# A change to a kernel

A Trainium2 kernel in Tile for eight cores. Each change is traced through the code before it is run; then its result is given, and at the end why.

## The inputs

From the reference program:

~~~python
kernel_name = 'mk_macaron_d1_jaxref_r8_4f45bb'
~~~

The reference program's inputs, by name, type and shape, before any split over the cores:

~~~text
L0_attn_x: bfloat16 [8, 1024, 128]
L0_attn_time_decay: bfloat16 [128]
L0_attn_time_first: bfloat16 [128]
L0_attn_time_mix_k: bfloat16 [1, 1, 128]
L0_attn_time_mix_v: bfloat16 [1, 1, 128]
L0_attn_time_mix_r: bfloat16 [1, 1, 128]
L0_attn_Wk: bfloat16 [128, 128]
L0_attn_Wv: bfloat16 [128, 128]
L0_attn_Wr: bfloat16 [128, 128]
L0_attn_Wo: bfloat16 [128, 128]
L0_ffn_Wq: bfloat16 [128, 512]
L0_ffn_Wkv: bfloat16 [128, 1024]
L0_ffn_Ws: bfloat16 [128, 8]
L0_ffn_Wo: bfloat16 [8, 64, 128]
L0_ffn_bo: bfloat16 [8, 128]
~~~

## The kernel

This version passes the check below.

~~~python
from concourse import bass, mybir
F32 = mybir.dt.float32
BF = mybir.dt.bfloat16
ACT = mybir.ActivationFunctionType
ALU = mybir.AluOpType
LN_S = 5.545177444479562
def input_shard_spec():
    return {"L0_attn_x": (("core_a", "core_b", "hbm"), None, None)}
class K:
    def __init__(self, tc, ins, outs, pools):
        self.tc, self.nc, self.ins, self.outs = tc, tc.nc, ins, outs
        self.const, self.work, self.big, self.psS, self.psA, self.psO = pools
        self.uid = 0
    def aux(self, shape, dtype=F32):
        self.uid += 1
        return self.psA.tile(list(shape), dtype, name="aux%d" % self.uid, tag="aux")
    def tmp(self, shape, dtype, tag, bufs=2):
        self.uid += 1
        return self.work.tile(list(shape), dtype, name="%s_%d" % (tag, self.uid), tag=tag, bufs=bufs)
    def setup(self):
        nc, ins, const = self.nc, self.ins, self.const
        P, G = "L0_attn_", "L0_ffn_"
        nc.scalar.preload_act_table_set("natural_log_exp_and_others")
        self.x0 = const.tile([128, 4, 2, 128], BF, name="x0")
        xv = ins[P + "x"][0].rearrange("(w p b) c -> p w b c", w=4, b=2)
        nc.sync.dma_start(out=self.x0[:, 0:1], in_=xv[:, 0:1])
        self.wkv = const.tile([128, 1024], BF, name="wkv")
        self.wq = const.tile([128, 512], BF, name="wq")
        self.ws = const.tile([128, 8], BF, name="ws")
        nc.scalar.dma_start(out=self.wq[:], in_=ins[G + "Wq"][:, :])
        nc.sync.dma_start(out=self.x0[:, 1:4], in_=xv[:, 1:4])
        nc.scalar.dma_start(out=self.wkv[:], in_=ins[G + "Wkv"][:, :])
        nc.sync.dma_start(out=self.ws[:], in_=ins[G + "Ws"][:, :])
        self.ident = const.tile([128, 128], BF, name="ident")
        nc.gpsimd.memset(self.ident[:], 0.0)
        nc.gpsimd.affine_select(
            out=self.ident[:], in_=self.ident[:], compare_op=ALU.not_equal, fill=1.0, base=0,
            pattern=[[-1, 128]], channel_multiplier=1)
        self.epsb = const.tile([128, 1], F32, name="epsb")
        nc.gpsimd.memset(self.epsb[:], 1e-5)
        self.tie = const.tile([128, 8, 2], F32, name="tie")
        nc.gpsimd.iota(self.tie[:], pattern=[[-1, 8], [0, 2]], base=0, channel_multiplier=0,
                       allow_small_or_imprecise_dtypes=True)
        nc.gpsimd.tensor_scalar(out=self.tie[:], in0=self.tie[:], scalar1=2.0 ** -21, scalar2=0.0, op0=ALU.mult, op1=ALU.add)
        self.ltri = const.tile([128, 128], BF, name="ltri")
        nc.gpsimd.memset(self.ltri[:], 0.0)
        nc.gpsimd.affine_select(
            out=self.ltri[:], in_=self.ltri[:], compare_op=ALU.is_ge, fill=1.0, base=0,
            pattern=[[-1, 128]], channel_multiplier=1)
        self.ones = const.tile([128, 128], BF, name="ones")
        nc.gpsimd.memset(self.ones[:], 1.0)
        self.iota2 = const.tile([128, 128, 2], BF, name="iota2")
        nc.gpsimd.iota(self.iota2[:], pattern=[[1, 128], [0, 2]], base=0, channel_multiplier=0,
                       allow_small_or_imprecise_dtypes=True)
        self.iotap = const.tile([128, 1], F32, name="iotap")
        nc.gpsimd.iota(self.iotap[:], pattern=[[0, 1]], base=0, channel_multiplier=1,
                       allow_small_or_imprecise_dtypes=True)
        self.vaug = [self.big.tile([128, 8, 8, 65], BF, name="vaug%d" % f) for f in range(2)]
        for v in self.vaug:
            nc.gpsimd.memset(v[:, :, :, 64:65], 1.0)
        self.lnsb = const.tile([128, 1], F32, name="lnsb")
        nc.gpsimd.memset(self.lnsb[:], -LN_S)
        self.xnt2 = self.big.tile([128, 1025], BF, name="xnt2")
        nc.gpsimd.memset(self.xnt2[:, 0:1], 0.0)
        self.aa = self.big.tile([128, 1025], F32, name="aa")
        self.bb = self.big.tile([128, 1025], F32, name="bb")
        nc.gpsimd.memset(self.aa[:, 0:1], 0.0)
        nc.gpsimd.memset(self.bb[:, 0:1], 0.0)
    def setup_m(self):
        nc, const = self.nc, self.const
        wT = const.tile([128, 2, 4, 128], BF, name="wT")
        for a, w in enumerate((self.wq, self.wkv)):
            pt = self.aux((128, 4, 128), BF)
            for hp in range(4):
                nc.tensor.transpose(pt[:, hp, :], w[:, hp * 128:hp * 128 + 128], self.ident[:])
            (nc.scalar.copy if a else nc.vector.tensor_copy)(wT[:, a], pt[:])
        self.M = const.tile([128, 2, 4, 128], BF, name="M")
        pm = self.psS.tile([128, 2, 4, 128], F32, name="pm", tag="S")
        for hp in range(4):
            for hb in range(2):
                s = slice(64 * hb, 64 * hb + 64)
                nc.tensor.matmul(pm[:, hb, hp, :], lhsT=wT[s, 0, hp, :], rhs=wT[s, 1, hp, :], start=True, stop=True)
        nc.scalar.copy(self.M[:], pm[:])
    def setup_late(self):
        nc, ins, const = self.nc, self.ins, self.const
        P, G = "L0_attn_", "L0_ffn_"
        self.wof = const.tile([128, 4, 128], BF, name="wof")
        nc.sync.dma_start(out=self.wof[:], in_=ins[G + "Wo"].rearrange("(a b) d e -> (b d) a e", b=2))
        boB = const.tile([16, 128], BF, name="boB")
        nc.sync.dma_start(out=boB[:], in_=ins[G + "bo"][:, :].unsqueeze(1).to_broadcast([8, 2, 128]))
        self.boblk = const.tile([16, 2, 128], BF, name="boblk")
        m2 = const.tile([16, 8, 2], F32, name="m2")
        nc.gpsimd.memset(m2[:], 0.0)
        nc.gpsimd.affine_select(
            out=m2[:], in_=m2[:], compare_op=ALU.not_equal, fill=1.0, base=0,
            pattern=[[-2, 8], [-1, 2]], channel_multiplier=1)
        sel2 = const.tile([16, 2], F32, name="sel2")
        nc.vector.tensor_reduce(out=sel2[:], in_=m2[:].rearrange("p h i -> p i h"), axis=mybir.AxisListType.X, op=ALU.add)
        for i in range(2):
            nc.gpsimd.tensor_scalar(out=self.boblk[:, i, :], in0=boB[:], scalar1=sel2[:, i:i + 1], scalar2=0.0,
                                    op0=ALU.mult, op1=ALU.add)
        def col(name, ap):
            raw = const.tile([128, 1], BF, name=name + "_b")
            nc.sync.dma_start(out=raw[:], in_=ap)
            t = const.tile([128, 1], F32, name=name)
            nc.gpsimd.tensor_copy(t[:], raw[:])
            return t
        td = col("td", ins[P + "time_decay"].rearrange("(p o) -> p o", o=1))
        self.u = col("tf", ins[P + "time_first"].rearrange("(p o) -> p o", o=1))
        mix = {n: col("mix" + n, ins[P + "time_mix_" + n].rearrange("a b (p o) -> p (a b o)", o=1)) for n in "kvr"}
        self.ew = const.tile([128, 1], F32, name="ew")
        nc.scalar.activation(self.ew[:], td[:], ACT.Exp)
        nc.scalar.activation(self.ew[:], self.ew[:], ACT.Exp, scale=-1.0)
        self.eu = const.tile([128, 1], F32, name="eu")
        nc.scalar.activation(self.eu[:], self.u[:], ACT.Exp)
        self.A, self.B = {}, {}
        pt = self.aux((128, 4, 128), BF)
        for k, (n, nm) in enumerate((("k", "Wk"), ("v", "Wv"), ("r", "Wr"), ("o", "Wo"))):
            raw = const.tile([128, 128], BF, name="raw" + n)
            nc.sync.dma_start(out=raw[:], in_=ins[P + nm][:, :])
            nc.tensor.transpose(pt[:, k, :], raw[:], self.ident[:])
        wt = const.tile([128, 4, 128], BF, name="wt")
        nc.vector.tensor_copy(wt[:], pt[:])
        self.wot = wt[:, 3, :]
        for k, n in enumerate("kvr"):
            om = const.tile([128, 1], F32, name="om" + n)
            nc.gpsimd.tensor_scalar(out=om[:], in0=mix[n][:], scalar1=-1.0, scalar2=1.0, op0=ALU.mult, op1=ALU.add)
            for d, s in ((self.A, mix[n]), (self.B, om)):
                d[n] = const.tile([128, 128], BF, name="AB%s%d" % (n, d is self.A))
                nc.gpsimd.tensor_scalar(out=d[n][:], in0=wt[:, k, :], scalar1=s[:], scalar2=0.0, op0=ALU.mult, op1=ALU.add)
    def layernorm(self, X, xn, w0, w1, engines):
        nc = self.nc
        V = nc.vector
        n = 2 * (w1 - w0)
        st = self.tmp([128, n, 6], F32, "st%d" % n)
        for k in range(n):
            V.bn_stats(st[:, k, :], X[:, w0 + k // 2, k % 2, :])
        sm, df, qq, rs, nb = (self.tmp([128, n], F32, t + str(n)) for t in ("sm", "df", "qq", "rs", "nb"))
        V.tensor_tensor(out=df[:], in0=st[:, :, 1], in1=st[:, :, 4], op=ALU.subtract)
        V.tensor_tensor(out=qq[:], in0=st[:, :, 2], in1=st[:, :, 5], op=ALU.add)
        V.tensor_tensor(out=df[:], in0=df[:], in1=df[:], op=ALU.mult)
        V.scalar_tensor_tensor(out=qq[:], in0=df[:], scalar=32.0, in1=qq[:], op0=ALU.mult, op1=ALU.add)
        nc.scalar.activation(rs[:], qq[:], ACT.Ln, bias=self.epsb[:], scale=1.0 / 128)
        nc.scalar.activation(rs[:], rs[:], ACT.Exp, scale=-0.5)
        V.tensor_tensor(out=sm[:], in0=st[:, :, 1], in1=st[:, :, 4], op=ALU.add)
        V.scalar_tensor_tensor(out=nb[:], in0=sm[:], scalar=-0.5, in1=rs[:], op0=ALU.mult, op1=ALU.mult)
        for k in range(n):
            o, i = xn[:, w0 + k // 2, k % 2, :], X[:, w0 + k // 2, k % 2, :]
            e = engines[k % len(engines)]
            if e == "A":
                nc.scalar.activation(o, i, ACT.Identity, bias=nb[:, k:k + 1], scale=rs[:, k:k + 1])
            else:
                (nc.vector if e == "V" else nc.gpsimd).tensor_scalar(
                    out=o, in0=i, scalar1=rs[:, k:k + 1], scalar2=nb[:, k:k + 1], op0=ALU.mult, op1=ALU.add)
    def transposed(self, xn, w):
        pt = self.aux((128, 2, 128), BF)
        for b in range(2):
            self.nc.tensor.transpose(pt[:, b, :], xn[:, w, b, :], self.ident[:])
        return pt
    def ffn_alloc(self, f):
        big = self.big
        s = type("F", (), {})()
        s.f = f
        s.xn = big.tile([128, 4, 2, 128], BF, name="xn%d" % f)
        s.xnT = big.tile([128, 4, 2, 128], BF, name="xnT%d" % f)
        s.v = self.vaug[f]
        s.scr = [self.nc.dram_tensor("scr%d_%d" % (f, w), [32, 128], BF) for w in range(4)]
        s.wpt, s.posB, s.wB, s.sel, s.G, s.selT, s.O = {}, {}, {}, {}, {}, {}, {}
        return s
    def ffn_tokens(self, s, w, vact):
        nc = self.nc
        V = nc.vector
        pt = self.transposed(s.xn, w)
        V.tensor_copy(s.xnT[:, w], pt[:])
        pl = self.aux((128, 2, 8))
        for b in range(2):
            nc.tensor.matmul(pl[:, b, :], lhsT=s.xnT[:, w, b, :], rhs=self.ws[:], start=True, stop=True)
        l = self.tmp([128, 8, 2], F32, "l")
        V.tensor_tensor(out=l[:], in0=pl[:].rearrange("p i h -> p h i"), in1=self.tie[:], op=ALU.add)
        top = self.tmp([128, 2, 8], F32, "top")
        for b in range(2):
            V.max(top[:, b, :], l[:, :, b])
        mask = self.tmp([128, 8, 2], BF, "mask")
        V.tensor_tensor(out=mask[:], in0=l[:], in1=top[:, :, 2].unsqueeze(1).to_broadcast([128, 8, 2]), op=ALU.is_ge)
        sg = self.tmp([128, 8, 2], F32, "sg")
        nc.scalar.activation(sg[:], l[:], ACT.Exp, scale=-1.0)
        pp = self.aux((128, 8, 2))
        nc.tensor.matmul(pp[:], lhsT=self.ltri[:], rhs=mask[:].rearrange("p h i -> p (h i)"), start=True, stop=False)
        nc.tensor.matmul(pp[:, :, 1], lhsT=self.ones[:], rhs=mask[:, :, 0], start=False, stop=True)
        wp = self.tmp([128, 2, 8, 2], BF, "wp")
        off = self.tmp([128, 8, 2], F32, "off")
        nc.gpsimd.tensor_scalar(out=off[:], in0=mask[:], scalar1=-256.0, scalar2=256.0, op0=ALU.mult, op1=ALU.add)
        V.tensor_tensor(out=wp[:, 1], in0=pp[:], in1=off[:], op=ALU.add)
        s.sel[w] = self.tmp([128, 8, 128, 2], BF, "sel", 2)
        V.tensor_tensor(
            out=s.sel[w][:], in0=self.iota2[:].unsqueeze(1).to_broadcast([128, 8, 128, 2]),
            in1=wp[:, 1].unsqueeze(2).to_broadcast([128, 8, 128, 2]), op=ALU.is_equal)
        V.tensor_scalar(out=sg[:], in0=sg[:], scalar1=1.0, scalar2=None, op0=ALU.add)
        V.reciprocal(sg[:], sg[:])
        V.scalar_tensor_tensor(out=wp[:, 0], in0=sg[:], scalar=0.5, in1=mask[:], op0=ALU.mult, op1=ALU.mult)
        pwt = self.aux((32, 128), BF)
        nc.tensor.transpose(pwt[:], wp[:].rearrange("p a h b -> p (a h b)"), self.ident[:])
        wpt = s.wpt[w] = self.tmp([32, 128], BF, "wpt", 5)
        V.tensor_copy(wpt[:], pwt[:])
        scr = s.scr[w]
        nc.sync.dma_start(out=scr[:, :], in_=wpt[:])
        s.posB[w] = self.tmp([128, 8, 256], BF, "posB", 3)
        nc.sync.dma_start(
            out=s.posB[w][:], in_=scr[16:32, :].rearrange("(o h b) t -> o h (b t)", o=1, h=8).to_broadcast([128, 8, 256]))
        s.wB[w] = self.tmp([128, 4, 256], BF, "wB", 3)
        for hb in range(2):
            nc.sync.dma_start(
                out=s.wB[w][64 * hb:64 * hb + 64],
                in_=scr[0:16, :].rearrange("(o a c b) t -> o c a (b t)", o=1, c=2, b=2)[:, hb].to_broadcast([64, 4, 256]))
        for b in range(2):
            pv = self.aux((128, 8, 64))
            nc.tensor.matmul(pv[:].rearrange("p h d -> p (h d)"), lhsT=s.xnT[:, w, b, :], rhs=self.wkv[:, 512:1024], start=True, stop=True)
            (nc.scalar.copy if vact[b] else V.tensor_copy)(s.v[:, 2 * w + b, :, 0:64], pv[:])
    def ffn_query(self, s, w):
        nc = self.nc
        xns = self.tmp([128, 8, 128], BF, "xns")
        Gs = s.G[w] = self.tmp([128, 8, 128], BF, "G")
        for a in range(2):
            px = self.aux((128, 4, 128))
            for b in range(2):
                nc.tensor.matmul(px[:], lhsT=s.xn[:, w, b, :], rhs=s.sel[w][:, 4 * a:4 * a + 4, :, b], start=(b == 0), stop=(b == 1))
            nc.vector.tensor_copy(xns[:, 4 * a:4 * a + 4], px[:])
        for a in range(2):
            pg = self.aux((128, 4, 128))
            for k in range(4):
                h = 4 * a + k
                nc.tensor.matmul(pg[:, k, :], lhsT=self.M[:, h % 2, h // 2, :], rhs=xns[:, h, :], start=True, stop=True)
            nc.scalar.copy(Gs[:, 4 * a:4 * a + 4], pg[:])
        s.selT[w] = self.tmp([128, 8, 256], BF, "selT")
        nc.vector.tensor_scalar(out=s.selT[w][:], in0=s.posB[w][:], scalar1=self.iotap[:], scalar2=None, op0=ALU.is_equal)
    def ffn_scores(self, s, w, j):
        nc = self.nc
        S = self.psS.tile([128, 2, 512], F32, name="S%d_%d_%d" % (s.f, w, j), tag="S")
        for a in range(2):
            nc.tensor.matmul(S[:, a, :], lhsT=s.xnT[:, j // 2, j % 2, :],
                             rhs=s.G[w][:, 4 * a:4 * a + 4].rearrange("p h t -> p (h t)"), start=True, stop=True)
        Pm = self.tmp([128, 8, 128], BF, "Pm", 3)
        nc.scalar.activation(Pm[:].rearrange("p (a h) t -> p a (h t)", a=2), S[:], ACT.Exp, scale=0.125)
        return Pm
    def ffn_values(self, s, w, j, Pm):
        if j == 0:
            s.O[w] = self.psO.tile([128, 2, 512], F32, name="O%d_%d" % (s.f, w), tag="O")
        for h in range(8):
            self.nc.tensor.matmul(s.O[w][:, h // 4, 65 * (h % 4):65 * (h % 4) + 65], lhsT=Pm[:, h, :], rhs=s.v[:, j, h, :],
                                  start=(j == 0 and h % 4 == 0), stop=(j == 7), skip_group_check=True)
    def ffn_finish(self, s, w, X, xout):
        nc = self.nc
        V = nc.vector
        O = s.O[w][:, :, 0:260].rearrange("p a (h d) -> p a h d", d=65)
        rc = self.tmp([128, 2, 4], F32, "rc")
        V.reciprocal(rc[:], O[:, :, :, 64])
        on = self.tmp([128, 2, 4, 64], BF, "on")
        V.tensor_tensor(out=on[:], in0=O[:, :, :, 0:64], in1=rc[:].unsqueeze(3).to_broadcast([128, 2, 4, 64]), op=ALU.mult)
        oT = self.tmp([128, 4, 256], BF, "oT")
        for a in range(2):
            pc = self.aux((128, 2, 256))
            for k in range(2):
                for hb in range(2):
                    h = 4 * a + 2 * k + hb
                    nc.tensor.matmul(pc[64 * hb:64 * hb + 64, k, :], lhsT=on[:, a, 2 * k + hb, :], rhs=s.selT[w][:, h, :], start=True, stop=True)
            V.tensor_tensor(out=oT[:, 2 * a:2 * a + 2], in0=pc[:], in1=s.wB[w][:, 2 * a:2 * a + 2], op=ALU.mult)
        py = self.aux((128, 2, 128))
        nc.tensor.matmul(py[:], lhsT=s.wpt[w][0:16, :], rhs=self.boblk[:], start=True, stop=False, skip_group_check=True)
        for b in range(2):
            for hp in range(4):
                nc.tensor.matmul(py[:, b, :], lhsT=oT[:, hp, 128 * b:128 * b + 128], rhs=self.wof[:, hp, :],
                                 start=False, stop=(hp == 3), skip_group_check=True)
        V.tensor_tensor(out=xout[:, w], in0=py[:], in1=X[:, w], op=ALU.add)
    def ffn_attention(self, s, X, xout, after):
        steps = [(w, j) for w in range(4) for j in range(8)]
        self.ffn_query(s, 0)
        Pm = {steps[0]: self.ffn_scores(s, 0, 0)}
        for k, (w, j) in enumerate(steps):
            if j == 2 and w + 1 < 4:
                self.ffn_query(s, w + 1)
            if k + 1 < len(steps):
                Pm[steps[k + 1]] = self.ffn_scores(s, *steps[k + 1])
            self.ffn_values(s, w, j, Pm.pop((w, j)))
            if j == 7:
                self.ffn_finish(s, w, X, xout)
                after(w)
    def rwkv(self, X, xn, xout, w):
        nc = self.nc
        V = nc.vector
        N = 256
        t0 = 256 * w
        xt = self.xnt2
        pt = self.transposed(xn, w)
        V.tensor_copy(xt[:, 1 + t0:1 + t0 + N].rearrange("c (p b) -> c b p", b=2), pt[:])
        pk, pr = self.aux((128, 2, N)), self.aux((128, N))
        for n, o in (("k", pk[:, 0, :]), ("v", pk[:, 1, :]), ("r", pr[:])):
            nc.tensor.matmul(o, lhsT=self.A[n][:], rhs=xt[:, 1 + t0:1 + t0 + N], start=True, stop=False)
            nc.tensor.matmul(o, lhsT=self.B[n][:], rhs=xt[:, t0:t0 + N], start=False, stop=True)
        E, Gk, er, Ev, Gv, den, num = (self.tmp([128, N], F32, t) for t in ("E", "Gk", "er", "Ev", "Gv", "den", "num"))
        nc.scalar.activation(E[:], pk[:, 0, :], ACT.Exp)
        V.tensor_tensor(out=Ev[:], in0=E[:], in1=pk[:, 1, :], op=ALU.mult)
        nc.scalar.activation(Gk[:], pk[:, 0, :], ACT.Exp, bias=self.u[:])
        nc.scalar.activation(er[:], pr[:], ACT.Exp, scale=-1.0)
        aa, bb = self.aa, self.bb
        for acc, d in ((bb, E), (aa, Ev)):
            V.tensor_tensor_scan(out=acc[:, 1 + t0:1 + t0 + N], data0=self.ew[:].to_broadcast([128, N]), data1=d[:],
                                 initial=acc[:, t0:t0 + 1] if w else 0.0, op0=ALU.mult, op1=ALU.add)
        nc.gpsimd.tensor_scalar(out=Gv[:], in0=Ev[:], scalar1=self.eu[:], scalar2=0.0, op0=ALU.mult, op1=ALU.add)
        nc.gpsimd.tensor_tensor(out=den[:], in0=Gk[:], in1=bb[:, t0:t0 + N], op=ALU.add)
        V.scalar_tensor_tensor(out=den[:], in0=er[:], scalar=1.0, in1=den[:], op0=ALU.add, op1=ALU.mult)
        nc.scalar.activation(den[:], den[:], ACT.Ln, scale=2.0 ** -8)
        nc.scalar.activation(den[:], den[:], ACT.Exp, scale=-1.0, bias=self.lnsb[:])
        nc.gpsimd.tensor_tensor(out=num[:], in0=Gv[:], in1=aa[:, t0:t0 + N], op=ALU.add)
        rw = self.tmp([128, N], BF, "rw")
        V.tensor_tensor(out=rw[:], in0=num[:], in1=den[:], op=ALU.mult)
        po = self.aux((128, 2, 128))
        rwv = rw[:].rearrange("c (p b) -> c b p", b=2)
        for b in range(2):
            nc.tensor.matmul(po[:, b, :], lhsT=rwv[:, b, :], rhs=self.wot, start=True, stop=True)
        V.tensor_tensor(out=xout[:, w], in0=po[:], in1=X[:, w], op=ALU.add)
    def run(self):
        nc, tc, big = self.nc, self.tc, self.big
        self.setup()
        shape = [128, 4, 2, 128]
        x1, x2 = big.tile(shape, F32, name="x1"), big.tile(shape, F32, name="x2")
        x3 = big.tile(shape, BF, name="x3")
        xnr = big.tile(shape, BF, name="xnr")
        f0, f1 = self.ffn_alloc(0), self.ffn_alloc(1)
        self.layernorm(self.x0, f0.xn, 0, 1, "VA")
        self.ffn_tokens(f0, 0, (1, 1))
        self.layernorm(self.x0, f0.xn, 1, 4, "VAPVAP")
        self.setup_m()
        for w in range(1, 4):
            self.ffn_tokens(f0, w, (1, 0))
        self.setup_late()
        def time_mix(w):
            self.layernorm(x1, xnr, w, w + 1, "P")
            self.rwkv(x1, xnr, x2, w)
            self.layernorm(x2, f1.xn, w, w + 1, "P")
            self.ffn_tokens(f1, w, (1, 0))
        self.ffn_attention(f0, self.x0, x1, lambda w: time_mix(w) if w < 3 else None)
        time_mix(3)
        every = big.tile([128, 4, 8, 256], BF, name="every")
        out = self.outs[0]
        with tc.collective(replica_groups=[list(range(8))], shared_outs=[every[:]], sems=4) as cc:
            def send(w):
                cc.remote_dma_broadcast_einops(every[:, w], x3[:, w].rearrange("p b c -> p (b c)"), remote_sem=cc.sems[w],
                                               repeat="R p f -> S p R f")
                cc.wait_inc(cc.sems[w], 16, acquire=[every[:, w]])
                ov = out.rearrange("r (w p b) c -> p w r (b c)", w=4, b=2)
                nc.sync.dma_start(out=ov[:, w], in_=every[:, w])
            self.ffn_attention(f1, x2, x3, send)
def kernel(tc, ins, outs):
    with (
        tc.sbuf_pool(name="const", bufs=1) as const,
        tc.sbuf_pool(name="work", bufs=1) as work,
        tc.sbuf_pool(name="big", bufs=1) as big,
        tc.psum_pool(name="psS", bufs=2) as psS,
        tc.psum_pool(name="psA", bufs=2) as psA,
        tc.psum_pool(name="psO", bufs=1) as psO,
    ):
        K(tc, ins, outs, (const, work, big, psS, psA, psO)).run()
~~~

## The check

Each version is built for the chip and then run in the instruction-level simulator with its race detector on. The run must end, and the outputs must be finite and agree with the reference within bounds. A version can fail by a data race, a semaphore race, a deadlock, NaN or inf, wrong values, a read of memory that it has not written, or a refusal by the build. The simulator fills memory that was never written with NaN and refuses most reads of bytes that still belong to an earlier tile. Tile gives a tile its slot at its first write; tiles of one tag take their slots in the order in which the code first writes them, while other ready work may be reordered; a deadlock over slots is found when the kernel is built.

## Change 1, to the kernel above

~~~diff
--- before.py
+++ after.py
@@ -20,17 +20,17 @@
     def setup(self):
         nc, ins, const = self.nc, self.ins, self.const
         P, G = "L0_attn_", "L0_ffn_"
-        nc.scalar.preload_act_table_set("natural_log_exp_and_others")
         self.x0 = const.tile([128, 4, 2, 128], BF, name="x0")
         xv = ins[P + "x"][0].rearrange("(w p b) c -> p w b c", w=4, b=2)
         nc.sync.dma_start(out=self.x0[:, 0:1], in_=xv[:, 0:1])
+        nc.sync.dma_start(out=self.x0[:, 1:4], in_=xv[:, 1:4])
         self.wkv = const.tile([128, 1024], BF, name="wkv")
         self.wq = const.tile([128, 512], BF, name="wq")
         self.ws = const.tile([128, 8], BF, name="ws")
+        nc.scalar.dma_start(out=self.ws[:], in_=ins[G + "Ws"][:, :])
         nc.scalar.dma_start(out=self.wq[:], in_=ins[G + "Wq"][:, :])
-        nc.sync.dma_start(out=self.x0[:, 1:4], in_=xv[:, 1:4])
         nc.scalar.dma_start(out=self.wkv[:], in_=ins[G + "Wkv"][:, :])
-        nc.sync.dma_start(out=self.ws[:], in_=ins[G + "Ws"][:, :])
+        nc.scalar.preload_act_table_set("natural_log_exp_and_others")
         self.ident = const.tile([128, 128], BF, name="ident")
         nc.gpsimd.memset(self.ident[:], 0.0)
         nc.gpsimd.affine_select(
@@ -73,7 +73,8 @@
             pt = self.aux((128, 4, 128), BF)
             for hp in range(4):
                 nc.tensor.transpose(pt[:, hp, :], w[:, hp * 128:hp * 128 + 128], self.ident[:])
-            (nc.scalar.copy if a else nc.vector.tensor_copy)(wT[:, a], pt[:])
+            nc.scalar.copy(wT[:, a], pt[:])
+            yield
         self.M = const.tile([128, 2, 4, 128], BF, name="M")
         pm = self.psS.tile([128, 2, 4, 128], F32, name="pm", tag="S")
         for hp in range(4):
@@ -81,6 +82,7 @@
                 s = slice(64 * hb, 64 * hb + 64)
                 nc.tensor.matmul(pm[:, hb, hp, :], lhsT=wT[s, 0, hp, :], rhs=wT[s, 1, hp, :], start=True, stop=True)
         nc.scalar.copy(self.M[:], pm[:])
+        yield
     def setup_late(self):
         nc, ins, const = self.nc, self.ins, self.const
         P, G = "L0_attn_", "L0_ffn_"
@@ -113,12 +115,14 @@
         nc.scalar.activation(self.ew[:], self.ew[:], ACT.Exp, scale=-1.0)
         self.eu = const.tile([128, 1], F32, name="eu")
         nc.scalar.activation(self.eu[:], self.u[:], ACT.Exp)
+        yield
         self.A, self.B = {}, {}
         pt = self.aux((128, 4, 128), BF)
         for k, (n, nm) in enumerate((("k", "Wk"), ("v", "Wv"), ("r", "Wr"), ("o", "Wo"))):
             raw = const.tile([128, 128], BF, name="raw" + n)
             nc.sync.dma_start(out=raw[:], in_=ins[P + nm][:, :])
             nc.tensor.transpose(pt[:, k, :], raw[:], self.ident[:])
+        yield
         wt = const.tile([128, 4, 128], BF, name="wt")
         nc.vector.tensor_copy(wt[:], pt[:])
         self.wot = wt[:, 3, :]
@@ -128,6 +132,7 @@
             for d, s in ((self.A, mix[n]), (self.B, om)):
                 d[n] = const.tile([128, 128], BF, name="AB%s%d" % (n, d is self.A))
                 nc.gpsimd.tensor_scalar(out=d[n][:], in0=wt[:, k, :], scalar1=s[:], scalar2=0.0, op0=ALU.mult, op1=ALU.add)
+            yield
     def layernorm(self, X, xn, w0, w1, engines):
         nc = self.nc
         V = nc.vector
@@ -138,11 +143,12 @@
         sm, df, qq, rs, nb = (self.tmp([128, n], F32, t + str(n)) for t in ("sm", "df", "qq", "rs", "nb"))
         V.tensor_tensor(out=df[:], in0=st[:, :, 1], in1=st[:, :, 4], op=ALU.subtract)
         V.tensor_tensor(out=qq[:], in0=st[:, :, 2], in1=st[:, :, 5], op=ALU.add)
+        V.tensor_tensor(out=sm[:], in0=st[:, :, 1], in1=st[:, :, 4], op=ALU.add)
         V.tensor_tensor(out=df[:], in0=df[:], in1=df[:], op=ALU.mult)
         V.scalar_tensor_tensor(out=qq[:], in0=df[:], scalar=32.0, in1=qq[:], op0=ALU.mult, op1=ALU.add)
         nc.scalar.activation(rs[:], qq[:], ACT.Ln, bias=self.epsb[:], scale=1.0 / 128)
         nc.scalar.activation(rs[:], rs[:], ACT.Exp, scale=-0.5)
-        V.tensor_tensor(out=sm[:], in0=st[:, :, 1], in1=st[:, :, 4], op=ALU.add)
+        yield
         V.scalar_tensor_tensor(out=nb[:], in0=sm[:], scalar=-0.5, in1=rs[:], op0=ALU.mult, op1=ALU.mult)
         for k in range(n):
             o, i = xn[:, w0 + k // 2, k % 2, :], X[:, w0 + k // 2, k % 2, :]
@@ -152,6 +158,7 @@
             else:
                 (nc.vector if e == "V" else nc.gpsimd).tensor_scalar(
                     out=o, in0=i, scalar1=rs[:, k:k + 1], scalar2=nb[:, k:k + 1], op0=ALU.mult, op1=ALU.add)
+        yield
     def transposed(self, xn, w):
         pt = self.aux((128, 2, 128), BF)
         for b in range(2):
@@ -165,13 +172,22 @@
         s.xnT = big.tile([128, 4, 2, 128], BF, name="xnT%d" % f)
         s.v = self.vaug[f]
         s.scr = [self.nc.dram_tensor("scr%d_%d" % (f, w), [32, 128], BF) for w in range(4)]
-        s.wpt, s.posB, s.wB, s.sel, s.G, s.selT, s.O = {}, {}, {}, {}, {}, {}, {}
+        s.wpt, s.posB, s.wB, s.sel, s.G, s.selT, s.O, s.P = {}, {}, {}, {}, {}, {}, {}, {}
         return s
-    def ffn_tokens(self, s, w, vact):
+    def ffn_keys(self, s, w):
+        pt = self.transposed(s.xn, w)
+        self.nc.vector.tensor_copy(s.xnT[:, w], pt[:])
+        yield
+    def ffn_v(self, s, w, vact):
+        nc = self.nc
+        for b in range(2):
+            pv = self.aux((128, 8, 64))
+            nc.tensor.matmul(pv[:].rearrange("p h d -> p (h d)"), lhsT=s.xnT[:, w, b, :], rhs=self.wkv[:, 512:1024], start=True, stop=True)
+            (nc.scalar.copy if vact[b] else nc.vector.tensor_copy)(s.v[:, 2 * w + b, :, 0:64], pv[:])
+            yield
+    def ffn_gate(self, s, w):
         nc = self.nc
         V = nc.vector
-        pt = self.transposed(s.xn, w)
-        V.tensor_copy(s.xnT[:, w], pt[:])
         pl = self.aux((128, 2, 8))
         for b in range(2):
             nc.tensor.matmul(pl[:, b, :], lhsT=s.xnT[:, w, b, :], rhs=self.ws[:], start=True, stop=True)
@@ -182,67 +198,72 @@
             V.max(top[:, b, :], l[:, :, b])
         mask = self.tmp([128, 8, 2], BF, "mask")
         V.tensor_tensor(out=mask[:], in0=l[:], in1=top[:, :, 2].unsqueeze(1).to_broadcast([128, 8, 2]), op=ALU.is_ge)
+        off = self.tmp([128, 8, 2], F32, "off")
+        V.tensor_scalar(out=off[:], in0=mask[:], scalar1=-256.0, scalar2=256.0, op0=ALU.mult, op1=ALU.add)
         sg = self.tmp([128, 8, 2], F32, "sg")
         nc.scalar.activation(sg[:], l[:], ACT.Exp, scale=-1.0)
+        yield
         pp = self.aux((128, 8, 2))
         nc.tensor.matmul(pp[:], lhsT=self.ltri[:], rhs=mask[:].rearrange("p h i -> p (h i)"), start=True, stop=False)
         nc.tensor.matmul(pp[:, :, 1], lhsT=self.ones[:], rhs=mask[:, :, 0], start=False, stop=True)
         wp = self.tmp([128, 2, 8, 2], BF, "wp")
-        off = self.tmp([128, 8, 2], F32, "off")
-        nc.gpsimd.tensor_scalar(out=off[:], in0=mask[:], scalar1=-256.0, scalar2=256.0, op0=ALU.mult, op1=ALU.add)
         V.tensor_tensor(out=wp[:, 1], in0=pp[:], in1=off[:], op=ALU.add)
         s.sel[w] = self.tmp([128, 8, 128, 2], BF, "sel", 2)
-        V.tensor_tensor(
-            out=s.sel[w][:], in0=self.iota2[:].unsqueeze(1).to_broadcast([128, 8, 128, 2]),
-            in1=wp[:, 1].unsqueeze(2).to_broadcast([128, 8, 128, 2]), op=ALU.is_equal)
+        for a in range(2):
+            V.tensor_tensor(
+                out=s.sel[w][:, 4 * a:4 * a + 4], in0=self.iota2[:].unsqueeze(1).to_broadcast([128, 4, 128, 2]),
+                in1=wp[:, 1, 4 * a:4 * a + 4].unsqueeze(2).to_broadcast([128, 4, 128, 2]), op=ALU.is_equal)
+        yield
         V.tensor_scalar(out=sg[:], in0=sg[:], scalar1=1.0, scalar2=None, op0=ALU.add)
         V.reciprocal(sg[:], sg[:])
         V.scalar_tensor_tensor(out=wp[:, 0], in0=sg[:], scalar=0.5, in1=mask[:], op0=ALU.mult, op1=ALU.mult)
+        yield
         pwt = self.aux((32, 128), BF)
         nc.tensor.transpose(pwt[:], wp[:].rearrange("p a h b -> p (a h b)"), self.ident[:])
         wpt = s.wpt[w] = self.tmp([32, 128], BF, "wpt", 5)
         V.tensor_copy(wpt[:], pwt[:])
         scr = s.scr[w]
         nc.sync.dma_start(out=scr[:, :], in_=wpt[:])
-        s.posB[w] = self.tmp([128, 8, 256], BF, "posB", 3)
+        s.posB[w] = self.tmp([128, 8, 256], BF, "posB", 4)
         nc.sync.dma_start(
             out=s.posB[w][:], in_=scr[16:32, :].rearrange("(o h b) t -> o h (b t)", o=1, h=8).to_broadcast([128, 8, 256]))
-        s.wB[w] = self.tmp([128, 4, 256], BF, "wB", 3)
+        s.wB[w] = self.tmp([128, 4, 256], BF, "wB", 4)
         for hb in range(2):
             nc.sync.dma_start(
                 out=s.wB[w][64 * hb:64 * hb + 64],
                 in_=scr[0:16, :].rearrange("(o a c b) t -> o c a (b t)", o=1, c=2, b=2)[:, hb].to_broadcast([64, 4, 256]))
-        for b in range(2):
-            pv = self.aux((128, 8, 64))
-            nc.tensor.matmul(pv[:].rearrange("p h d -> p (h d)"), lhsT=s.xnT[:, w, b, :], rhs=self.wkv[:, 512:1024], start=True, stop=True)
-            (nc.scalar.copy if vact[b] else V.tensor_copy)(s.v[:, 2 * w + b, :, 0:64], pv[:])
+        yield
     def ffn_query(self, s, w):
         nc = self.nc
         xns = self.tmp([128, 8, 128], BF, "xns")
-        Gs = s.G[w] = self.tmp([128, 8, 128], BF, "G")
         for a in range(2):
             px = self.aux((128, 4, 128))
             for b in range(2):
                 nc.tensor.matmul(px[:], lhsT=s.xn[:, w, b, :], rhs=s.sel[w][:, 4 * a:4 * a + 4, :, b], start=(b == 0), stop=(b == 1))
             nc.vector.tensor_copy(xns[:, 4 * a:4 * a + 4], px[:])
+            yield
+        Gs = self.tmp([128, 8, 128], BF, "G", 3)
         for a in range(2):
             pg = self.aux((128, 4, 128))
             for k in range(4):
                 h = 4 * a + k
                 nc.tensor.matmul(pg[:, k, :], lhsT=self.M[:, h % 2, h // 2, :], rhs=xns[:, h, :], start=True, stop=True)
             nc.scalar.copy(Gs[:, 4 * a:4 * a + 4], pg[:])
+            yield
+        s.G[w] = Gs
+    def ffn_selT(self, s, w):
         s.selT[w] = self.tmp([128, 8, 256], BF, "selT")
-        nc.vector.tensor_scalar(out=s.selT[w][:], in0=s.posB[w][:], scalar1=self.iotap[:], scalar2=None, op0=ALU.is_equal)
+        self.nc.vector.tensor_scalar(out=s.selT[w][:], in0=s.posB[w][:], scalar1=self.iotap[:], scalar2=None, op0=ALU.is_equal)
     def ffn_scores(self, s, w, j):
         nc = self.nc
         S = self.psS.tile([128, 2, 512], F32, name="S%d_%d_%d" % (s.f, w, j), tag="S")
         for a in range(2):
             nc.tensor.matmul(S[:, a, :], lhsT=s.xnT[:, j // 2, j % 2, :],
                              rhs=s.G[w][:, 4 * a:4 * a + 4].rearrange("p h t -> p (h t)"), start=True, stop=True)
-        Pm = self.tmp([128, 8, 128], BF, "Pm", 3)
+        Pm = s.P[w, j] = self.tmp([128, 8, 128], BF, "Pm", 12)
         nc.scalar.activation(Pm[:].rearrange("p (a h) t -> p a (h t)", a=2), S[:], ACT.Exp, scale=0.125)
-        return Pm
-    def ffn_values(self, s, w, j, Pm):
+    def ffn_values(self, s, w, j):
+        Pm = s.P.pop((w, j))
         if j == 0:
             s.O[w] = self.psO.tile([128, 2, 512], F32, name="O%d_%d" % (s.f, w), tag="O")
         for h in range(8):
@@ -256,6 +277,7 @@
         V.reciprocal(rc[:], O[:, :, :, 64])
         on = self.tmp([128, 2, 4, 64], BF, "on")
         V.tensor_tensor(out=on[:], in0=O[:, :, :, 0:64], in1=rc[:].unsqueeze(3).to_broadcast([128, 2, 4, 64]), op=ALU.mult)
+        yield
         oT = self.tmp([128, 4, 256], BF, "oT")
         for a in range(2):
             pc = self.aux((128, 2, 256))
@@ -264,6 +286,7 @@
                     h = 4 * a + 2 * k + hb
                     nc.tensor.matmul(pc[64 * hb:64 * hb + 64, k, :], lhsT=on[:, a, 2 * k + hb, :], rhs=s.selT[w][:, h, :], start=True, stop=True)
             V.tensor_tensor(out=oT[:, 2 * a:2 * a + 2], in0=pc[:], in1=s.wB[w][:, 2 * a:2 * a + 2], op=ALU.mult)
+        yield
         py = self.aux((128, 2, 128))
         nc.tensor.matmul(py[:], lhsT=s.wpt[w][0:16, :], rhs=self.boblk[:], start=True, stop=False, skip_group_check=True)
         for b in range(2):
@@ -271,85 +294,184 @@
                 nc.tensor.matmul(py[:, b, :], lhsT=oT[:, hp, 128 * b:128 * b + 128], rhs=self.wof[:, hp, :],
                                  start=False, stop=(hp == 3), skip_group_check=True)
         V.tensor_tensor(out=xout[:, w], in0=py[:], in1=X[:, w], op=ALU.add)
-    def ffn_attention(self, s, X, xout, after):
-        steps = [(w, j) for w in range(4) for j in range(8)]
-        self.ffn_query(s, 0)
-        Pm = {steps[0]: self.ffn_scores(s, 0, 0)}
-        for k, (w, j) in enumerate(steps):
-            if j == 2 and w + 1 < 4:
-                self.ffn_query(s, w + 1)
-            if k + 1 < len(steps):
-                Pm[steps[k + 1]] = self.ffn_scores(s, *steps[k + 1])
-            self.ffn_values(s, w, j, Pm.pop((w, j)))
-            if j == 7:
-                self.ffn_finish(s, w, X, xout)
-                after(w)
+        yield
     def rwkv(self, X, xn, xout, w):
         nc = self.nc
         V = nc.vector
+        P = nc.vector if w == 3 else nc.gpsimd
         N = 256
         t0 = 256 * w
         xt = self.xnt2
         pt = self.transposed(xn, w)
         V.tensor_copy(xt[:, 1 + t0:1 + t0 + N].rearrange("c (p b) -> c b p", b=2), pt[:])
+        yield
         pk, pr = self.aux((128, 2, N)), self.aux((128, N))
         for n, o in (("k", pk[:, 0, :]), ("v", pk[:, 1, :]), ("r", pr[:])):
             nc.tensor.matmul(o, lhsT=self.A[n][:], rhs=xt[:, 1 + t0:1 + t0 + N], start=True, stop=False)
             nc.tensor.matmul(o, lhsT=self.B[n][:], rhs=xt[:, t0:t0 + N], start=False, stop=True)
         E, Gk, er, Ev, Gv, den, num = (self.tmp([128, N], F32, t) for t in ("E", "Gk", "er", "Ev", "Gv", "den", "num"))
         nc.scalar.activation(E[:], pk[:, 0, :], ACT.Exp)
+        nc.scalar.activation(er[:], pr[:], ACT.Exp, scale=-1.0)
         V.tensor_tensor(out=Ev[:], in0=E[:], in1=pk[:, 1, :], op=ALU.mult)
-        nc.scalar.activation(Gk[:], pk[:, 0, :], ACT.Exp, bias=self.u[:])
-        nc.scalar.activation(er[:], pr[:], ACT.Exp, scale=-1.0)
+        yield
         aa, bb = self.aa, self.bb
+        P.tensor_scalar(out=Gk[:], in0=E[:], scalar1=self.eu[:], scalar2=0.0, op0=ALU.mult, op1=ALU.add)
+        P.tensor_scalar(out=Gv[:], in0=Ev[:], scalar1=self.eu[:], scalar2=0.0, op0=ALU.mult, op1=ALU.add)
         for acc, d in ((bb, E), (aa, Ev)):
             V.tensor_tensor_scan(out=acc[:, 1 + t0:1 + t0 + N], data0=self.ew[:].to_broadcast([128, N]), data1=d[:],
                                  initial=acc[:, t0:t0 + 1] if w else 0.0, op0=ALU.mult, op1=ALU.add)
-        nc.gpsimd.tensor_scalar(out=Gv[:], in0=Ev[:], scalar1=self.eu[:], scalar2=0.0, op0=ALU.mult, op1=ALU.add)
-        nc.gpsimd.tensor_tensor(out=den[:], in0=Gk[:], in1=bb[:, t0:t0 + N], op=ALU.add)
+        yield
+        P.tensor_tensor(out=den[:], in0=Gk[:], in1=bb[:, t0:t0 + N], op=ALU.add)
         V.scalar_tensor_tensor(out=den[:], in0=er[:], scalar=1.0, in1=den[:], op0=ALU.add, op1=ALU.mult)
         nc.scalar.activation(den[:], den[:], ACT.Ln, scale=2.0 ** -8)
         nc.scalar.activation(den[:], den[:], ACT.Exp, scale=-1.0, bias=self.lnsb[:])
-        nc.gpsimd.tensor_tensor(out=num[:], in0=Gv[:], in1=aa[:, t0:t0 + N], op=ALU.add)
+        P.tensor_tensor(out=num[:], in0=Gv[:], in1=aa[:, t0:t0 + N], op=ALU.add)
+        yield
         rw = self.tmp([128, N], BF, "rw")
         V.tensor_tensor(out=rw[:], in0=num[:], in1=den[:], op=ALU.mult)
+        yield
         po = self.aux((128, 2, 128))
         rwv = rw[:].rearrange("c (p b) -> c b p", b=2)
         for b in range(2):
             nc.tensor.matmul(po[:, b, :], lhsT=rwv[:, b, :], rhs=self.wot, start=True, stop=True)
         V.tensor_tensor(out=xout[:, w], in0=po[:], in1=X[:, w], op=ALU.add)
+        yield
+    def spawn(self, gen):
+        self.active.append(gen)
+        return gen
+    def tick(self, n=1):
+        for _ in range(n):
+            for g in list(self.active):
+                if g in self.active and next(g, self) is self:
+                    self.active.remove(g)
+    def ensure(self, gen):
+        for _ in gen:
+            pass
+        if gen in self.active:
+            self.active.remove(gen)
     def run(self):
         nc, tc, big = self.nc, self.tc, self.big
+        self.active = []
         self.setup()
         shape = [128, 4, 2, 128]
         x1, x2 = big.tile(shape, F32, name="x1"), big.tile(shape, F32, name="x2")
         x3 = big.tile(shape, BF, name="x3")
         xnr = big.tile(shape, BF, name="xnr")
         f0, f1 = self.ffn_alloc(0), self.ffn_alloc(1)
-        self.layernorm(self.x0, f0.xn, 0, 1, "VA")
-        self.ffn_tokens(f0, 0, (1, 1))
-        self.layernorm(self.x0, f0.xn, 1, 4, "VAPVAP")
-        self.setup_m()
-        for w in range(1, 4):
-            self.ffn_tokens(f0, w, (1, 0))
-        self.setup_late()
-        def time_mix(w):
-            self.layernorm(x1, xnr, w, w + 1, "P")
-            self.rwkv(x1, xnr, x2, w)
-            self.layernorm(x2, f1.xn, w, w + 1, "P")
-            self.ffn_tokens(f1, w, (1, 0))
-        self.ffn_attention(f0, self.x0, x1, lambda w: time_mix(w) if w < 3 else None)
-        time_mix(3)
+        def seq(*gens):
+            for g in gens:
+                yield from g
+        first = seq(self.layernorm(self.x0, f0.xn, 0, 1, "VA"), self.ffn_keys(f0, 0), self.ffn_gate(f0, 0))
+        sm = self.setup_m()
+        rest = seq(self.layernorm(self.x0, f0.xn, 1, 4, "PAPAPA"), self.ffn_v(f0, 0, (1, 1)))
+        others = {w: seq(self.ffn_keys(f0, w), self.ffn_v(f0, w, (1, 0))) for w in range(1, 4)}
+        gates = {w: self.ffn_gate(f0, w) for w in range(1, 4)}
+        next(first)
+        next(first)
+        next(sm)
+        next(first)
+        next(sm)
+        next(first)
+        self.ensure(sm)
+        next(rest)
+        next(first)
+        q = {(0, w): self.ffn_query(f0, w) for w in range(4)}
+        q.update({(1, w): self.ffn_query(f1, w) for w in range(4)})
+        next(rest)
+        self.ensure(q[0, 0])
+        self.ensure(first)
+        self.ensure(rest)
+        pre = {}
+        def mix_keys(w):
+            yield from self.ffn_finish(f0, w, self.x0, x1)
+            yield from self.layernorm(x1, xnr, w, w + 1, "VA" if w == 3 else "P")
+            yield from self.rwkv(x1, xnr, x2, w)
+            yield from self.layernorm(x2, f1.xn, w, w + 1, "VA" if w == 3 else "P")
+            yield from self.ffn_keys(f1, w)
+            yield from self.ffn_v(f1, w, (1, 0))
+            pre["k", w] = True
+        def mix(w):
+            yield from mix_keys(w)
+            yield from self.ffn_gate(f1, w)
+        mixes = {w: mix(w) for w in range(4)}
+        late = self.setup_late()
+        steps = [(w, j) for w in range(4) for j in range(8)]
+        for k, (w, j) in enumerate(steps):
+            if w == 0 and j % 2 == 0 and j:
+                self.ensure(others[j // 2])
+                self.spawn(gates[j // 2])
+            if (w, j) == (0, 1):
+                self.spawn(late)
+            if j == 0:
+                self.ensure(q[0, w])
+            self.ffn_scores(f0, w, j)
+            if k >= 2:
+                pw, pj = steps[k - 2]
+                self.ffn_values(f0, pw, pj)
+                if pj == 7:
+                    self.spawn(mixes[pw])
+            if j == 4:
+                self.ffn_selT(f0, w)
+                if w < 3:
+                    self.ensure(gates[w + 1])
+                    self.spawn(q[0, w + 1])
+            self.tick()
         every = big.tile([128, 4, 8, 256], BF, name="every")
         out = self.outs[0]
+        ov = out.rearrange("r (w p b) c -> p w r (b c)", w=4, b=2)
         with tc.collective(replica_groups=[list(range(8))], shared_outs=[every[:]], sems=4) as cc:
             def send(w):
+                yield from self.ffn_finish(f1, w, x2, x3)
                 cc.remote_dma_broadcast_einops(every[:, w], x3[:, w].rearrange("p b c -> p (b c)"), remote_sem=cc.sems[w],
                                                repeat="R p f -> S p R f")
                 cc.wait_inc(cc.sems[w], 16, acquire=[every[:, w]])
-                ov = out.rearrange("r (w p b) c -> p w r (b c)", w=4, b=2)
                 nc.sync.dma_start(out=ov[:, w], in_=every[:, w])
-            self.ffn_attention(f1, x2, x3, send)
+                yield
+            scores = [(0, j) for j in range(6)] + [(1, j) for j in range(6)]
+            scores += [(w, j) for w in range(2) for j in (6, 7)] + [(w, j) for w in (2, 3) for j in range(8)]
+            values = [(w, j) for w in range(4) for j in range(8)]
+            for pw, pj in steps[-2:]:
+                self.ffn_values(f0, pw, pj)
+            self.spawn(mixes[3])
+            self.ensure(mixes[0])
+            self.spawn(q[1, 0])
+            done, v = set(), 0
+            for k, (w, j) in enumerate(scores):
+                if j == 0:
+                    self.ensure(mixes[w])
+                    self.ensure(q[1, w])
+                if j == 6 and w == 0:
+                    while ("k", 3) not in pre:
+                        self.tick()
+                self.ffn_scores(f1, w, j)
+                done.add((w, j))
+                n = 0
+                while v < 32 and values[v] in done and (v + 2 <= len(done)) and n < 2:
+                    if values[v] == (w, j) or (len(done) < 32 and v + 2 > len(done)):
+                        break
+                    vw, vj = values[v]
+                    self.ffn_values(f1, vw, vj)
+                    v += 1
+                    n += 1
+                    if vj == 3:
+                        self.ffn_selT(f1, vw)
+                    if vj == 7:
+                        self.spawn(send(vw))
+                        break
+                if (w, j) in ((0, 1), (1, 5), (2, 3)):
+                    self.ensure(mixes[w + 1])
+                    self.spawn(q[1, w + 1])
+                self.tick()
+            while v < 32:
+                vw, vj = values[v]
+                self.ffn_values(f1, vw, vj)
+                v += 1
+                if vj == 3:
+                    self.ffn_selT(f1, vw)
+                if vj == 7:
+                    self.spawn(send(vw))
+            while self.active:
+                self.tick()
 def kernel(tc, ins, outs):
     with (
         tc.sbuf_pool(name="const", bufs=1) as const,
~~~

### Trace

1. The diff, hunk by hunk.
   - `setup`: DMA order on the sync and scalar queues; table preload after the scalar DMAs.
   - `setup_m`, `setup_late`, `layernorm`: become generators; one copy moves to ScalarE, and `sm` moves up.
   - `ffn_tokens`: split into `ffn_keys`, `ffn_v`, `ffn_gate`. `off` moves to VectorE, `sel` is built in halves, `posB` and `wB` go from 3 to 4 slots.
   - `ffn_query`: yields, `G` gets 3 slots, `s.G[w]` is bound at the end. `ffn_selT` is split off.
   - `ffn_scores`, `ffn_values`: `Pm` goes through `s.P`, 12 slots. `ffn_finish` yields.
   - `rwkv`: yields; `Gk` is now `E*eu`; `P` is VectorE for w=3.
   - `run`: `spawn`, `tick`, `ensure`, two hand-made loops, and a reordered `scores` list for f1.

2. Startup. `first` has 2+1+4 segments. Its calls give layernorm, `xn`, `wT[0]`, keys, `wT[1]`, gate 1, then `ensure(sm)` makes `self.M`, and gate 2 makes `sel[0]`. `ensure(q[0, 0])` then reads `xn`, `sel[0]` and `M`, all written above it. `ensure(first)` makes `posB[0]` and `ensure(rest)` makes `v` blocks 0 and 1. Nothing is read early here.

3. Arithmetic and operands. `exp(k+u)` equals `exp(k)*exp(u)`, and `eu` comes from `late`, spawned at k=1. `late` has five segments, on the ticks of k=1 to 5, so `eu`, `wot`, `A`, `B` and `boblk` exist before `mixes[0]` starts at k=9. The two `P` engines touch only SBUF operands in those lines, so GpSimd meets no PSUM operand, which the Trainium skill's PSUM page forbids.

4. Slots of `aux` (2 banks). Does a held tile block its successors? Only `late`'s `pt` crosses a yield. It is written on the tick of k=2 and read first thing on the tick of k=3. Between them `gates[1]` writes and reads a single `pl`. Every other `aux` tile is read in its own segment, so the two slots suffice.

5. psO has one slot. f0: values (w,7) spawns `mixes[w]`, and the tick of the same k runs finish segment 1, which reads O before values (w+1,0). `mixes[3]` is spawned before the f1 loop; its first tick follows scores (0,0), and the first f1 value is issued at the second trip because `v + 2 <= len(done)` fails at 0+2<=1. For f1, the final `while v < 32` has no tick, so how far is v by then? From trip 20 on v is one behind `done`; after trip 31, v=31. Only (3,7) remains, so no O tile is opened past an unread one.

6. Other tags. `Pm`: after scores (1,5), 12 are issued and 6 consumed, leaving 6 of 12 slots live. `sel`, 2 slots: f0 `sel[3]` at k=7 follows `q[0,1]`'s reads on the ticks of k=4 and 5; f1 `sel[0]` at k=26 follows `q[0,2]` at k=12 and 13. `wB`, 4 slots: f1 `wB[0]` is written on the tick of k=28, after finish(0) used f0 `wB[0]` at k=10. SBUF growth is 18 KiB for `Pm`, 4 for `posB`, 2 for `wB`, 2 for `G`; the sum is near 175 KiB of the roughly 208 KiB that the Trainium skill's SBUF page gives, far from the edge.

7. f0 attention. Scores (0,2) read `xnT[:, 1]`: `if w == 0 and j % 2 == 0 and j: self.ensure(others[j // 2])` writes it first. The same line covers j=4 and j=6. For f0, each key block precedes its score.

8. f1 attention: who writes `xnT[:, j // 2]` before each score of w=0? Blocks: j=0,1 need `mixes[0]`; j=2,3 `mixes[1]`; j=4,5 `mixes[2]`; j=6,7 `mixes[3]`. `self.ensure(mixes[w])` at j=0 covers block 0. After scores (0,1), `self.ensure(mixes[w + 1])` runs `mixes[1]`, covering block 1. For block 3, `while ("k", 3) not in pre: self.tick()` covers j=6. For block 2 the explicit ensure is at (1,5), six trips after (0,5). Do ticks alone bring `mixes[2]` far enough by (0,4)?

9. Segments of `mixes[w]`: finish 3 (after `on`, after `oT`, end), layernorm 2, `rwkv` 6 (after the `xt` copy, `Ev`, the scans, `num`, `rw`, end), layernorm 2, then keys. So keys are segment 3+2+6+2+1 = 14, and `ffn_v` segments 15 and 16.

10. Ticks given to `mixes[2]`: values (2,7) is step 23, issued at k=25, which spawns it. Ticks at k=25 to 31 make 7 segments. `tick()` has n=1 and advances each active generator once. In the f1 loop, the ticks after (0,0), (0,1), (0,2), (0,3) make 8, 9, 10, 11. No `ensure(mixes[2])` occurs there: the call at (0,0) is `mixes[0]`, the one at (0,1) is `mixes[1]`. At scores (0,4), segment 11 is the last one run, which is the end of `rwkv(2)`. The second layernorm and `ffn_keys(f1, 2)` have not been emitted.

11. Consequence. `ffn_scores(f1, 0, 4)` emits `lhsT=s.xnT[:, j // 2, j % 2, :]` with j//2=2. `f1.xnT` is a `big` tile of its own name, written so far only at blocks 0 and 1. No earlier instruction writes block 2, so tracking accesses in code order gives this matmul no producer for those bytes; the later `tensor_copy` into `s.xnT[:, w]` instead becomes ordered after the read. Scores (0,5) come at segment 12 and have the same fault. `ffn_values(f1, 0, 4)` reads `v[:, 4, :, 0:64]`, written by segment 15: the (0,4) value is issued in the trip of (0,5), again before its producer. The `vaug` memset fills only column 64.

12. Could anything else have filled block 2? `ffn_keys(f1, 2)` is the only writer of that range, and its only caller is `mix_keys(2)`. Nothing clears the tile.

13. Remaining places. `ensure` calls keep the mixes in order 0,1,2,3, so `xt[:, t0]` and the scan seeds come from an earlier w. Sends use separate `cc.sems[w]`. No slot cycle was found that would stop the build earlier.

14. Forecast: the build finds no slot cycle, and the fault in step 11 is fixed by code order, so it occurs on every schedule. The matmul for f1 scores (0,4) should read `xnT` bytes that were never written. NaN in the output would be only its consequence.

Verdict before the run: it reads memory that it has not written, or goes out of bounds (chance of passing: 4 in 100).

### Result

The version read memory that it had not written, or went out of bounds.

~~~text
concourse.bass_interp.WorkerFailure: Worker process crashed during simulation: 1 (exit code 1), 2 (exit code 1), 3 (exit code 1), 4 (exit code 1), 5 (exit code 1), 6 (exit code 1), 7 (exit code 1), 8 (exit code 1)
Worker 1 raised RuntimeError: Attempt to read data for sbuf tensor xnT1_162 (id: 30) accessed memory that's uninitialized
(The other workers' errors are in this exception's `raised`, and on stderr.)
~~~

## Trying a fix

Steps 8 to 11 found this fault. `xnT1_162` is f1's `xnT`, whose block 2 the scores of (0, 4) read before `ffn_keys(f1, 2)`; all eight workers stop on it. The repair must emit keys and values of block 2 first, as the `("k", 3)` wait does for block 3.

~~~diff
--- before.py
+++ after.py
@@ -441,6 +441,6 @@
                     self.ensure(mixes[w])
                     self.ensure(q[1, w])
-                if j == 6 and w == 0:
-                    while ("k", 3) not in pre:
+                if j in (4, 6) and w == 0:
+                    while ("k", j // 2) not in pre:
                         self.tick()
                 self.ffn_scores(f1, w, j)
~~~

`pre["k", 2]` is set after `ffn_v`, so scores and values of block 2 follow their writers. Six more ticks take `mixes[2]` from segment 11 to 17 and `mixes[3]` from 4 to 10. Their two-slot tags stay free: `sel[2]` follows the reads by `q[1, 0]`, and `sel[3]` those by `q[1, 1]`. The values list and psO order are unchanged. A race hidden behind the stop is the remaining risk. Chance of passing: 88 in 100.

The patched version passed the check.

The run confirms that waiting for block 2 before scores (0, 4) removes the stop, and that no further fault lay behind it in the simulator; the patched version was not run on a chip. The patch cures the fault, v included. It gives up a little interleaving: keys need three of the six ticks. Each tick also moves a segment of `mixes[3]` ahead of these scores; the first one moves the last segment of `q[1, 1]`, and the second only binds `s.G[1]`. No further place in the code shows this gap.

## Why change 1 failed

Tile orders accesses as the code writes them, so a read emitted before its producer gets no wait for it. In the first kernel `time_mix(3)` was complete before the second attention, so every key and value block of f1 stood before its first score.

The order of the code alone would give wrong scores on a chip too, since the matmul would use whatever SBUF holds (not run).

The trace in hindsight. Steps 9 to 11 decided it, and their count stands on recounting. Step 13 is false in its reason: "`ensure` calls keep the mixes in order 0,1,2,3". No `ensure(mixes[2])` comes before (1,5), while `mixes[3]` reaches its `rwkv` segments from the tick after (0,5), or within the new wait in the patched version. Its order behind `mixes[2]` comes from being spawned 7 ticks later, with one segment per tick; the conclusion there survives. The result settles that the build finds no slot cycle first. The second fault of step 11, `v[:, 4, :, 0:64]` read before its writer, was not reported, since the score read comes first; the patched version lacks it, because `pre["k", w]` is set after `ffn_v`.

To carry over. When straight code becomes generators advanced by a tick, count for each reader the segments its producer has run by then, above all where a loop's order is changed and only some trips carry a guard.
